# A change to a kernel

A Trainium2 kernel in raw Bass. Each change is traced through the code before it is run; then its result is given, and at the end why.

## The inputs

The reference program's inputs, by name, type and shape:

~~~text
x: float32 [3125, 48]
src: int32 [53125]
dst: int32 [53125]
edge_attr_40: float32 [53125, 40]
edge_weight: float32 [53125]
node_type_119: int32 [3125]
node_vec: float32 [3125]
L0_gnn_timestep: float32 [1]
L0_gnn_Wtm: float32 [128, 128]
L0_gnn_btm: float32 [128]
L0_gnn_W_in: float32 [48, 144]
L0_gnn_b_in: float32 [144]
L0_gnn_g_in: float32 [144]
L0_gnn_be_in: float32 [144]
L0_gnn_Wt1: float32 [128, 432]
L0_gnn_bt1: float32 [432]
L0_gnn_Wc1: float32 [144, 432]
L0_gnn_bc1: float32 [432]
L0_gnn_g1: float32 [432]
L0_gnn_be1: float32 [432]
L0_gnn_Wt2: float32 [128, 144]
L0_gnn_bt2: float32 [144]
L0_gnn_Wc2: float32 [432, 144]
L0_gnn_bc2: float32 [144]
L0_gnn_g2: float32 [144]
L0_gnn_be2: float32 [144]
L0_gnn_W_out: float32 [144, 48]
L0_gnn_b_out: float32 [48]
L0_gnn_g_out: float32 [48]
L0_gnn_be_out: float32 [48]
L1_gnn_W_self1: float32 [48, 48]
L1_gnn_W_neigh1: float32 [48, 48]
L1_gnn_b1: float32 [48]
L1_gnn_W_self2: float32 [48, 48]
L1_gnn_W_neigh2: float32 [48, 48]
L1_gnn_b2: float32 [48]
L3_gnn_W1: float32 [48, 40]
L3_gnn_b1: float32 [48]
L3_gnn_W2: float32 [48, 48]
L3_gnn_b2: float32 [48]
L3_gnn_emb: float32 [119, 32]
L3_gnn_adaptW: float32 [32, 32]
L3_gnn_gamma: float32 [48]
L3_gnn_beta: float32 [48]
~~~

## The kernel

This version passes the check below. Parts that the changes do not touch are left out, as marked.

~~~python
from contextlib import ExitStack
import numpy as np
import concourse.bass as bass
from concourse import mybir
F32 = mybir.dt.float32
F16 = mybir.dt.float16
I32 = mybir.dt.int32
ALU = mybir.AluOpType
ACT = mybir.ActivationFunctionType
AX = mybir.AxisListType.X
N, E, C, RBF, NEL, GD = 3125, 53125, 48, 40, 119, 32
P = 128
NT = -(-N // P)
NP = NT * P
TAIL = N - (NT - 1) * P
C3, C9 = 3 * C, 9 * C
C2P = 2 * C
EPS = 1e-5
LOW = 4096.0
WIN = 16
NWIN = -(-N // WIN)
NC = NWIN * WIN
CODE = 64
WCH = 4
NCHUNK = 4 * (-(-E // 512))
EP = NCHUNK * P
NB = NCHUNK // 4
QT = [6, 6, 6, 7]
QCOL = [0, 768, 1536, 2304]
QW = [768, 768, 768, NC - 2304]
QMAX = max(QW)
SW = 7 * P
M2, M3 = 4, 2
R2, R3 = C9 // M2, C3 // M3
HALF = NC // 2
SC = 7
SCW = NC // SC
HROW = C + GD + 2
CA = C + 1
def two_pi_parts():
    a = 6.28125
    b = float(np.float32(2 * np.pi - a))
    return a, b, float(2 * np.pi - a - b)
def build(nc, d, out):
    with ExitStack() as ctx:
        def sb(name, shape, dt):
            return ctx.enter_context(nc.sbuf_tensor(name, shape, dt))
        def sem(name):
            return ctx.enter_context(nc.semaphore(name))
        adj = sb("adj", [P, NT, NC], F16)
        big = sb("big", [P, 3600], F32)
        H = sb("H", [P, 7200], F16)
        S = sb("S", [P, 3, SW], F32)
        X = sb("X", [P, NT, C], F32)
# ... lines 55 to 58 left out
        dinv = sb("dinv", [P, NT], F32)
        rdeg = sb("rdeg", [P, NT], F32)
        nvec = sb("nvec", [P, NT], F32)
        rtot = sb("rtot", [P, NT], F32)
        stat = sb("stat", [P, 2, NT], F32)
        sq = sb("sq", [P, C3], F32)
# ... lines 65 to 72 left out
        ps = ctx.enter_context(nc.psum_tensor("ps", [P, 8, 512], F32))
        G_d = nc.dram_tensor("gate_edges", [NB, P, 4 * C], F32, kind="Internal").ap()
        E1_d = nc.dram_tensor("emb_src_edges", [NB, P, 4 * GD], F32, kind="Internal").ap()
        TN1_d = nc.dram_tensor("emb_nodes", [NP, GD], F32, kind="Internal").ap()
        HV_d = nc.dram_tensor("hv_nodes", [NP, HROW], F32, kind="Internal").ap()
        DI_d = nc.dram_tensor("dinv_row", [NP], F32, kind="Internal").ap()
        R2_d = nc.dram_tensor("relu2", [R2, M2, NC], F32, kind="Internal").ap()
        R3_d = nc.dram_tensor("relu3", [R3, M3, NC], F32, kind="Internal").ap()
        ID_d = nc.dram_tensor("identity", [P, P], F16, kind="Internal").ap()
        bigC3 = big[:, :].rearrange("p (t f) -> p t f", f=C3)
        hA = big[:, 0:1200].rearrange("p (t f) -> p t f", f=C)
        hT = big[:, 1200:2400].rearrange("p (t f) -> p t f", f=C)
        hY = big[:, 2400:3600].rearrange("p (t f) -> p t f", f=C)
        H1 = H[:, 0:2400].rearrange("p (t g h f) -> p t g h f", g=1, h=2, f=C)
# ... lines 87 to 108 left out
        ident16 = wreg[:, 1040:1104].bitcast(F16)
# ... lines 110 to 147 left out
        def late(words):
            nonlocal o1
            o1 += words
            return af[:, o1 - words:o1]
# ... lines 152 to 161 left out
        CB = {}
# ... lines 163 to 167 left out
        def col(nm, rows=P):
            a, w = CB[nm]
            return cols[0:rows, a:a + w]
        names = """in_small in_edges in_types in_x in_cw tables_tt tables_T t_onehot t_mm t_evac tn_stored
            consts ones_row c0_cmp c0_sum c0_ready keys_prep dve_step act_step pool_step
            t_emb t_mm1 t_rel t_mm2 bias_ready t_r
            key_ready onehots_built win_done win_evac
            attr_in0 attr_in1 z_done silu_done gate_done g_evac gstored0 gstored1 cw_ready
            pool_passed ones_ready deg_mm deg_row deg_tr rows_summed total_mm total_ready all_keys_ready all_onehots0 all_onehots1 all_used0 all_used1 all_step all_step_passed
            all_evac all_deg deg_col dinv_stored dinv_in
            var_ready std_ready h_scaled h_hi h_res h_ready spmm_done spmm_evac
            n1_done n1_evac nq_done nq_evac fe_done fe_evac r_stored bn_read
            bn_in bn_mm bn_cent bn_sq bn_aff
            w0_in w1_in w1_ready w2_in w3_in w4_in w5_in w6_in w7_in fold_t fold_mm fold_w ring0 ring1 ring2 ring3
            cv_done cv_evac tr_done tr_evac self_done self_evac
            ident_ready ident_kept flip_done flip_evac flip_cols adj_i adj_noi adj_t e1_in0 e1_in1 e1_got0 e1_got1 e1_st0 e1_st1
            hv_ready hv_stored late_in lcw_ready l_in0 l_in1 l_got0 l_got1 l_msg l_hi l_res l_lo l_oh l_mm
            agg_evac agg_mm out_ready out_done relu_in relu_out padz""".split()
        s = {n: sem(n) for n in names}
        class Chain:
            def __init__(self, eng, semaphore):
                self.eng, self.sem, self.n = eng, semaphore, 0
            def __call__(self, instruction):
                self.n += 1
                instruction.then_inc(self.sem, 1)
                self.eng.wait_ge(self.sem, self.n)
        block = ctx.enter_context(nc.Block())
        GCN_FEATURE = (1, 2)
        def turned(k):
            return dinv_q[0:C, 0:512] if k % 2 else S[0:C, 2, 0:512]
        GROUPS = [1, 3, 3, 1, 1, 1, 1, 1]
        UNIT0 = [4 * sum(GROUPS[:i]) for i in range(9)]
        NODE_ORDER = {3: 0, 4: 1, 5: 2, 6: 3, 7: 4}
        FLIPS = [(x, list(range(y, min(y + 4, x + 1)))) for x in range(NT) for y in range(0, x + 1, 4)]
        FLIP_COLS = [sum(any(y != x for y in ys) for x, ys in FLIPS[:k + 1]) for k in range(len(FLIPS))]
        PARTS = [(t, min(t + 5, NT)) for t in range(0, NT, 5)]
        NPART = len(PARTS)
        FE0 = {1: 0, 2: 4 * 2 * M2}
        def quarter_used(eng, i, q):
            if i == 0:
                eng.wait_ge(s["n1_done"], sum(QT[:q + 1]))
            elif i in GCN_FEATURE:
                eng.wait_ge(s["fe_done"], FE0[i] + 2 * (M2 if i == 1 else M3) * (q + 1))
            else:
                eng.wait_ge(s["nq_done"], 4 * NODE_ORDER[i] + q + 1)
        def bc(ap, n):
            return ap.broadcast_to(n)
        def pb(name, n=P):
            return d[name][None, :].broadcast_to([n, d[name].shape[0]])
# ... lines 217 to 225 left out
        def _(sp):
# ... lines 227 to 233 left out
            sp.dma_start(X[:, :, :], d["x"].rearrange("(t p) f -> p t f", p=P)).then_inc(s["in_x"], 16)
            sp.wait_ge(s["ident_ready"], 1)
            sp.dma_start(ID_d, ident16).then_inc(s["ident_kept"], 16)
            sp.wait_ge(s["padz"], 1)
            def load_attr(b, par):
                sp.wait_ge(s["silu_done"], b + 1)
                sp.dma_start(attr[:, par, :], d["edge_attr"][:, bass.ds(b * 512, 512)]).then_inc(s[f"attr_in{par}"], 16)
            def store_gate(b, par):
                sp.wait_ge(s["g_evac"], b + 3)
                sp.dma_start(G_d[bass.ds(b, 1), :, :].rearrange("o p f -> (o p) f"), gst[:, par, :]).then_inc(s[f"gstored{par}"], 16)
# ... lines 244 to 259 left out
            sp.wait_ge(s["deg_col"], 1)
            sp.dma_start(DI_d.rearrange("(t p) -> p t", p=P), dinv[:, :], allow_slow_non_contiguous=True).then_inc(s["dinv_stored"], 16)
            sp.wait_ge(s["dinv_stored"], 16)
            def dinv_quarter(i, q):
                k = 4 * (i - 1) + q
                if k:
                    sp.wait_ge(s["spmm_evac"], UNIT0[i] + 3 * q)
                sp.dma_start(dinv_q[:, 0:QW[q]], DI_d[None, QCOL[q]:QCOL[q] + QW[q]].broadcast_to([P, QW[q]])).then_inc(s["dinv_in"], 16)
            def store_relu(i, q, dram, rows, m):
                k0 = FE0[i] + 2 * m * (q + 1)
                sp.wait_ge(s["fe_evac"], k0)
                sp.dma_start(dram[:, :, QCOL[q]:QCOL[q] + QW[q]], rst[0:rows, 0:m, 0:QW[q]]).then_inc(s["r_stored"], 16)
            def ring_tiles(i, dram, rows, m):
                for t in range(NT):
                    k = NT * (i - 1) + t
                    if t >= 4:
                        sp.wait_ge(s["cv_done"], NT * (i - 1) + t - 3)
                    wd = min(P, NC - P * t)
                    slot = Sflat[0:rows, (t % 4) * 512:(t % 4) * 512 + m * P].rearrange("p (m n) -> p m n", m=m)
                    sp.dma_start(slot[:, :, 0:wd], dram[:, :, P * t:P * t + wd]).then_inc(s[f"ring{t % 4}"], 16)
# ... lines 280 to 288 left out
            sp.dma_start(w[0:R2, 0:M2 * C3].rearrange("p (m f) -> p m f", m=M2), d["Wc2"].rearrange("(m p) f -> p m f", m=M2)).then_inc(s["w2_in"], 16)
            sp.wait_ge(s["r_stored"], 64)
            ring_tiles(1, R2_d, R2, M2)
            for q in range(4):
                dinv_quarter(2, q)
                if q:
                    store_relu(2, q - 1, R3_d, R3, M3)
            store_relu(2, 3, R3_d, R3, M3)
            quarter_used(sp, 2, 3)
            sp.dma_start(w[0:R3, 0:M3 * C].rearrange("p (m f) -> p m f", m=M3), d["W_out"].rearrange("(m p) f -> p m f", m=M3)).then_inc(s["w3_in"], 16)
            for k, nm in enumerate(("b_out", "g_out", "be_out")):
                sp.dma_start(w[:, C3 + C * k:C3 + C * k + C], pb(nm)).then_inc(s["w3_in"], 16)
            sp.wait_ge(s["r_stored"], 128)
            ring_tiles(2, R3_d, R3, M3)
            sp.wait_ge(s["bn_aff"], 2)
            for k, nm in enumerate(("W_self1", "W_neigh1", "sb1", "W_self2", "W_neigh2", "sb2")):
                if nm[0] == "s":
                    sp.dma_start(w[:, C * k:C * k + C], pb(nm)).then_inc(s["w4_in"], 16)
                else:
                    sp.dma_start(w[0:C, C * k:C * k + C], d[nm]).then_inc(s["w4_in"], 16)
                    if "neigh" in nm:
                        sp.dma_start(w[C:C2P, C * k:C * k + C], d[nm]).then_inc(s["w4_in"], 16)
            sp.wait_ge(s["ident_kept"], 16)
            sp.dma_start(ident16, ID_d).then_inc(s["w4_in"], 16)
            sp.wait_ge(s["adj_t"], 1)
            for k, nm in enumerate(("gamma", "beta")):
                sp.dma_start(w[:, 512 + C * k:512 + C * k + C], pb(nm)).then_inc(s["w6_in"], 16)
            sp.dma_start(ldst, d["dst"]).then_inc(s["late_in"], 16)
            sp.dma_start(lsrc_i, d["src"]).then_inc(s["late_in"], 16)
            sp.dma_start(lcw, d["edge_weight"]).then_inc(s["late_in"], 16)
            for q in range(4):
                sp.wait_ge(s["hv_ready"], q + 1)
                t0, t1 = 6 * q, 6 * q + QT[q]
                sp.dma_start(HV_d[P * t0:P * t1, 0:C].rearrange("(t p) f -> p t f", p=P), hT[:, t0:t1, :]).then_inc(s["hv_stored"], 16)
            sp.wait_ge(s["e1_st0"], 16 * NB)
            sp.wait_ge(s["e1_st1"], 16 * NB)
            def load_late(b, par):
                sp.wait_ge(s["l_msg"], b + 1)
                sp.dma_start(lg[:, par, :, :].rearrange("p k f -> p (k f)"), G_d[bass.ds(b, 1), :, :].rearrange("o p f -> (o p) f")).then_inc(s[f"l_in{par}"], 16)
                sp.dma_start(le[:, par, :, :].rearrange("p k f -> p (k f)"), E1_d[bass.ds(b, 1), :, :].rearrange("o p f -> (o p) f")).then_inc(s[f"l_in{par}"], 16)
# ... lines 329 to 337 left out
        def _(pool):
# ... lines 339 to 348 left out
            def pair_keys(pair, slot):
# ... lines 350 to 358 left out
                pool.sem_inc(s["pool_passed"], 1)
                g.tensor_scalar(key[:, slot, 1, :, :], key[:, slot, 1, :, :], float(WIN), -1.0, ALU.min, ALU.max).then_inc(s["pool_step"], 1)
                pool.wait_ge(s["pool_step"], w + 2)
                for j in range(2):
# ... lines 363 to 367 left out
            def load_sources(b, par):
                pool.dma_start(e1ix[:, par, :], d["src"][:, bass.ds(b * 4, 4)]).then_inc(s[f"e1_in{par}"], 16)
            def gather_half(b, par, h, turn):
                if turn is not None:
                    pool.wait_ge(s[f"e1_st{h}"], turn)
                    pool.sem_inc(s["pool_passed"], 1)
                for k in range(2):
                    g.indirect_dma_start(out=e1st[:, h, k, :], out_offset=None, in_=TN1_d,
                                         in_offset=bass.IndirectOffsetOnAxis(ap=e1ix[:, par, 2 * h + k:2 * h + k + 1], axis=0)).then_inc(s[f"e1_got{h}"], 16)
            def store_half(b, h, turn):
                pool.wait_ge(s[f"e1_got{h}"], turn)
                pool.dma_start(E1_d[bass.ds(b, 1), :, 2 * GD * h:2 * GD * h + 2 * GD].rearrange("o p f -> (o p) f"),
                               e1st[:, h, :, :].rearrange("p k f -> p (k f)")).then_inc(s[f"e1_st{h}"], 16)
            def gather_batch(i, par, more=True):
                b = i * 2 + par
                pool.wait_ge(s[f"e1_in{par}"], i * 16 + 16)
                pool.sem_inc(s["pool_passed"], 1)
                first = isinstance(b, int) and b == 0
                gather_half(b, par, 0, None if first else b * 16)
                gather_half(b, par, 1, None if first else b * 16)
                store_half(b, 0, b * 32 + 32)
                store_half(b, 1, b * 32 + 32)
                if more:
                    load_sources(b + 2, par)
# ... lines 392 to 405 left out
            def gather_dst(b, par):
                pool.wait_ge(s["l_hi"], b + 1)
                g.tensor_copy(lix[:, par, :], ldst[:, bass.ds(b * 4, 4)]).then_inc(s["pool_step"], 1)
                pool.wait_ge(s["pool_step"], b + (NWIN + 1))
                pool.sem_inc(s["pool_passed"], 1)
                for k in range(4):
                    g.indirect_dma_start(out=lh[:, par, k, :], out_offset=None, in_=HV_d,
                                         in_offset=bass.IndirectOffsetOnAxis(ap=lix[:, par, k:k + 1], axis=0)).then_inc(s[f"l_got{par}"], 16)
# ... lines 414 to 417 left out
        def _(dve):
# ... lines 419 to 430 left out
            step(v.tensor_scalar(comb[:, :], comb[:, :], half[:, 0:1], None, ALU.mult))
            v.tensor_scalar(ident16, iota16, pidx[:, 0:1], None, ALU.is_equal).then_inc(s["ident_ready"], 1)
            dve.wait_ge(s["in_edges"], 48)
            step(v.tensor_copy(last_f, last_i))
# ... lines 435 to 447 left out
            A, B, D = two_pi_parts()
# ... lines 449 to 474 left out
            def cutoff(wd, k, r, m, act_at):
                step(v.tensor_scalar(k, wd, 1.0 / 12.0, 12582912.0, ALU.mult, ALU.add))
                step(v.tensor_scalar(k, k, -12582912.0, None, ALU.add))
                step(v.scalar_tensor_tensor(r, k, -12.0, wd, ALU.mult, ALU.add))
                step(v.tensor_scalar(k, r, -1.0, None, ALU.mult))
                step(v.tensor_tensor(r, r, k, ALU.max))
                step(v.tensor_scalar(r, r, float(-np.pi / 6), float(np.pi / 2), ALU.mult, ALU.add))
                v.tensor_scalar(m, wd, 6.0, 0.5, ALU.is_lt, ALU.mult).then_inc(s["cw_ready"], 1)
                dve.wait_ge(s["t_emb"], act_at)
                dve.wait_ge(s["cw_ready"], 1 if act_at == 2 else 2)
                step(v.tensor_scalar(r, r, 1.0, None, ALU.add))
                step(v.tensor_tensor(wd, r, m, ALU.mult))
# ... lines 487 to 498 left out
            def window_onehots(pair, slot, half_):
                w, par = pair * 2 + half_, half_
                if half_ == 0:
                    dve.wait_ge(s["key_ready"], pair + 1)
                dve.wait_ge(s["win_done"], w + 1)
                for k in range(WCH):
                    v.tensor_scalar(mov[:, par, k, :], iota_w, key[:, slot, 0, half_, k:k + 1], None, ALU.is_equal)
                    last = v.tensor_scalar(sta[:, par, k, :], iota16, key[:, slot, 2, half_, k:k + 1], None, ALU.is_equal)
                last.then_inc(s["onehots_built"], 1)
            def gate_out(b, par, turn):
                dve.wait_ge(s["gate_done"], b + 3)
                if not (isinstance(turn, int) and turn == 0):
                    dve.wait_ge(s[f"gstored{par}"], turn * 16)
                v.tensor_tensor(gst[:, par, :].rearrange("p (k f) -> p k f", k=4), ps[:, 4 + par, 0:4 * C].rearrange("p (k f) -> p k f", k=4),
                                bc(cw[:, bass.ds(b * 4, 4)].unsqueeze(2), [P, 4, C]), ALU.mult).then_inc(s["g_evac"], 1)
            def windows_and_gates(i):
                window_onehots(i * 2, 0, 0)
                window_onehots(i * 2, 0, 1)
                if not isinstance(i, int):
                    gate_out(i * 2 - 1, 1, i - 1)
                window_onehots(i * 2 + 1, 1, 0)
                window_onehots(i * 2 + 1, 1, 1)
                gate_out(i * 2, 0, i)
# ... lines 522 to 525 left out
            nsq = [0]
            def sqrt_of(a, n, rows=P, meanwhile=()):
                nsq[0] += 1
                v.tensor_copy(sq[0:rows, 0:n], a).then_inc(s["var_ready"], 1)
                for b in meanwhile:
                    gate_out(b, b % 2, b // 2)
                dve.wait_ge(s["std_ready"], nsq[0])
            def layernorm(out_h, tmp, positive=True, src=None, meanwhile=(), tiles=(0, NT)):
                t0, t1 = tiles
                n = t1 - t0
                src = (X[:, :, :] if src is None else src)[:, t0:t1, :]
                out_h, tmp = out_h[:, t0:t1, :], tmp[:, t0:t1, :]
                mean, var = stat[:, 0, t0:t1], stat[:, 1, t0:t1]
                step(v.tensor_reduce(mean, src, AX, ALU.add))
                step(v.tensor_scalar(mean, mean, 1.0 / C, None, ALU.mult))
                step(v.tensor_tensor(out_h, src, bc(mean.unsqueeze(2), [P, n, C]), ALU.subtract))
                step(v.tensor_tensor(tmp, out_h, out_h, ALU.mult))
                step(v.tensor_reduce(var, tmp, AX, ALU.add))
                step(v.tensor_scalar(var, var, 1.0 / C, EPS, ALU.mult, ALU.add))
                sqrt_of(var, n, meanwhile=meanwhile)
                step(v.reciprocal(var, sq[:, 0:n]))
                scale = bc(var.unsqueeze(2), [P, n, C])
                if positive:
                    step(v.scalar_tensor_tensor(out_h, out_h, 0.0, scale, ALU.max, ALU.mult))
                else:
                    step(v.tensor_tensor(out_h, out_h, scale, ALU.mult))
# ... lines 552 to 554 left out
            def read_degrees(step):
                step(v.memset(stat[:, 0, :], 0.0))
                step(v.tensor_copy(stat[:, 0, 0:NT - 1], ps[:, 7, 0:NT - 1]))
                step(v.tensor_copy(stat[0:NC - P * (NT - 1), 0, NT - 1:NT], ps[0:NC - P * (NT - 1), 7, NT - 1:NT]))
            dve.wait_ge(s["deg_tr"], 1)
            read_degrees(step)
            v.tensor_reduce(rowsum, stat[:, 0, :], AX, ALU.add).then_inc(s["rows_summed"], 1)
            for b in (NB - 4, NB - 3):
                gate_out(b, b % 2, b // 2)
# ... lines 564 to 568 left out
            with dve.If(missed > 0):
                dve.sem_inc(s["all_evac"], 1)
                with dve.Fori(0, NWIN) as w:
                    v.tensor_tensor(all_keys, dst_f, bc(wtab[:, bass.ds(w, 1)], [P, NCHUNK]), ALU.subtract).then_inc(s["all_keys_ready"], 1)
                    dve.wait_ge(s["all_keys_ready"], w * 3 + 1)
                    v.tensor_scalar(all_keys, all_keys, float(WIN), -1.0, ALU.min, ALU.max).then_inc(s["all_keys_ready"], 1)
                    dve.wait_ge(s["all_keys_ready"], w * 3 + 2)
                    v.tensor_tensor(all_keys, all_keys, hi_f, ALU.add).then_inc(s["all_keys_ready"], 1)
# ... lines 577 to 589 left out
                read_degrees(Chain(dve, s["all_step"]))
            def diagonal(op):
                for t in range(NT):
                    wd = min(P, NC - P * t)
                    i = v.tensor_tensor(adj[0:wd, t, P * t:P * t + wd], adj[0:wd, t, P * t:P * t + wd], ident16[0:wd, 0:wd], op)
                return i
            diagonal(ALU.add).then_inc(s["adj_i"], 1)
            step(v.tensor_scalar(stat[:, 1, :], stat[:, 0, :], 1.0, None, ALU.add))
            step(v.tensor_scalar(rdeg[:, :], stat[:, 0, :], 1.0, None, ALU.max))
            step(v.reciprocal(rdeg[:, :], rdeg[:, :]))
            sqrt_of(stat[:, 1, :], NT, meanwhile=(NB - 2, NB - 1))
            v.reciprocal(dinv[:, :], sq[:, 0:NT]).then_inc(s["deg_col"], 1)
            dve.wait_ge(s["deg_col"], 1)
            step(v.memset(Sflat[:, :], 0.0))
            nsplit = [0]
            def split(val, hview, scale=None, rest=None, relu=False, meanwhile=None):
                k = nsplit[0] = nsplit[0] + NPART
                k -= NPART
                rest = val if rest is None else rest
                def scaled(n):
                    if n == NPART:
                        return
                    a_, b_ = PARTS[n]
                    x_ = val[:, a_:b_, :]
                    if scale is None:
                        dve.sem_inc(s["h_scaled"], 1)
                    elif relu:
                        v.scalar_tensor_tensor(x_, x_, 0.0, bc(scale[:, a_:b_].unsqueeze(2), list(x_.shape)), ALU.max, ALU.mult).then_inc(s["h_scaled"], 1)
                    else:
                        v.tensor_tensor(x_, x_, bc(scale[:, a_:b_].unsqueeze(2), list(x_.shape)), ALU.mult).then_inc(s["h_scaled"], 1)
                scaled(0)
                for n, (a_, b_) in enumerate(PARTS):
                    scaled(n + 1)
                    if n == 0 and meanwhile is not None:
                        meanwhile()
                    if scale is not None:
                        dve.wait_ge(s["h_scaled"], k + n + 1)
                    dve.wait_ge(s["h_hi"], k + n + 1)
                    grouped = "p t (g f) -> p t g f"
                    v.tensor_tensor(rest[:, a_:b_, :].rearrange(grouped, f=C), val[:, a_:b_, :].rearrange(grouped, f=C), hview[:, a_:b_, :, 0, :],
                                    ALU.subtract).then_inc(s["h_res"], 1)
            def rows_of(region, k, w):
                return region[:, k * w:(k + 1) * w]
            def bn_nodes(k, val, F, gB, bB):
                dve.wait_ge(s["bn_mm"], 2 * k + 1)
                step(v.tensor_scalar(sq[:, 0:F], ps[:, 4, 0:F], 1.0 / N, None, ALU.mult))
                v.tensor_tensor(val, val, bc(sq[:, 0:F].unsqueeze(1), [P, NT, F]), ALU.subtract).then_inc(s["bn_cent"], 1)
                dve.wait_ge(s["bn_cent"], k + 1)
                dve.wait_ge(s["bn_mm"], 2 * k + 2)
                step(v.tensor_scalar(sq[:, 0:F], ps[:, 5, 0:F], 1.0 / N, EPS, ALU.mult, ALU.add))
                nsq[0] += 1
                dve.sem_inc(s["var_ready"], 1)
                dve.wait_ge(s["std_ready"], nsq[0])
                step(v.reciprocal(sq[:, 0:F], sq[:, 0:F]))
                step(v.tensor_tensor(sq[:, 0:F], sq[:, 0:F], gB, ALU.mult))
                step(v.tensor_tensor(val, val, bc(sq[:, 0:F].unsqueeze(1), [P, NT, F]), ALU.mult))
                step(v.tensor_tensor(val, val, bc(bB.unsqueeze(1), [P, NT, F]), ALU.add))
                dve.sem_inc(s["bn_aff"], 1)
# ... lines 648 to 662 left out
            def out_degree(t):
                v.tensor_reduce(rtot[:, t:t + 1], adj[:, t, :], AX, ALU.add)
# ... lines 665 to 681 left out
            def stats_of(i, q, rows, m):
                hw = QW[q] // 2
                for c in range(2):
                    for mi in range(m):
                        k = FE0[i] + (2 * q + c) * m + mi
                        dve.wait_ge(s["fe_evac"], k + 1)
                        n = min(hw, N - QCOL[q] - c * hw)
                        v.bn_stats(bnst[0:rows, mi, 2 * q + c, :], rst[0:rows, mi, c * hw:c * hw + n]).then_inc(s["bn_read"], 1)
# ... lines 690 to 730 left out
            v.memset(Sflat[:, :], 0.0).then_inc(s["w1_ready"], 1)
            def node_quarters(i, fn):
                for q in range(4):
                    k = 4 * NODE_ORDER[i] + q
                    dve.wait_ge(s["nq_done"], k + 1)
                    n, t0 = QT[q], 6 * q
                    fn(ps[:, 4 + q % 2, 0:n * C].rearrange("p (t f) -> p t f", f=C), t0, n)
                    dve.sem_inc(s["nq_evac"], 1)
            def out_conv(p_, t0, n):
                step(v.tensor_tensor(hY[:, t0:t0 + n, :], p_, bc(dinv[:, t0:t0 + n].unsqueeze(2), [P, n, C]), ALU.mult))
                step(v.tensor_tensor(hY[:, t0:t0 + n, :], hY[:, t0:t0 + n, :], bc(wreg[:, C3:C3 + C].unsqueeze(1), [P, n, C]), ALU.add))
            node_quarters(3, out_conv)
            bn_nodes(1, hY, C, wreg[:, C3 + C:C3 + 2 * C], wreg[:, C3 + 2 * C:C3 + 3 * C])
            step(v.scalar_tensor_tensor(X[:, :, :], hY, 0.0, X[:, :, :], ALU.max, ALU.add))
            dve.wait_ge(s["w4_in"], 144)
            layernorm(hA, hT)
            split(hA, H1, rest=hT, meanwhile=lambda: diagonal(ALU.subtract).then_inc(s["adj_noi"], 1))
            step(v.tensor_scalar(wreg[0:C2P, C:2 * C], wreg[0:C2P, C:2 * C], half[0:C2P, 0:1], None, ALU.mult))
            step(v.tensor_scalar(wreg[0:C2P, 4 * C:5 * C], wreg[0:C2P, 4 * C:5 * C], half[0:C2P, 0:1], None, ALU.mult))
            step(v.tensor_copy(wreg[:, 288:416], ident16))
            dve.sem_inc(s["w1_ready"], 1)
            def self_term(layer, bB):
                for j in range(7):
                    k = 7 * layer + j
                    n = min(4, NT - 4 * j)
                    dve.wait_ge(s["tr_done"], k + 1)
                    v.tensor_copy(turned(k)[:, 0:n * P], ps[0:C, 4 + k % 2, 0:n * P]).then_inc(s["tr_evac"], 1)
                    dve.wait_ge(s["self_done"], k + 1)
                    v.tensor_tensor(hY[:, 4 * j:4 * j + n, :], ps[:, 6 + k % 2, 0:n * C].rearrange("p (t f) -> p t f", f=C),
                                    bc(bB.unsqueeze(1), [P, n, C]), ALU.add).then_inc(s["self_evac"], 1)
                dve.wait_ge(s["self_evac"], 7 * layer + 7)
            def sage(dst, relu):
                def fn(p_, t0, n):
                    a = hT[:, t0:t0 + n, :]
                    step(v.tensor_tensor(a, p_, bc(rdeg[:, t0:t0 + n].unsqueeze(2), [P, n, C]), ALU.mult))
                    step(v.tensor_tensor(a, a, hY[:, t0:t0 + n, :], ALU.add))
                    if relu:
                        step(v.tensor_scalar(dst[:, t0:t0 + n, :], a, 0.0, None, ALU.max))
                    else:
                        step(v.tensor_tensor(dst[:, t0:t0 + n, :], dst[:, t0:t0 + n, :], a, ALU.add))
                return fn
            self_term(0, wreg[:, 2 * C:3 * C])
            node_quarters(4, sage(hA, True))
            split(hA, H1, rest=hT)
            self_term(1, wreg[:, 5 * C:6 * C])
            node_quarters(5, sage(X, False))
            layernorm(hA, hT)
            for k, (x, ys) in enumerate(FLIPS):
                dve.wait_ge(s["flip_done"], k + 1)
                ys = [y for y in ys if y != x]
                if not ys:
                    continue
                n, wx = len(ys), min(P, NC - P * x)
                src_ = ps[:, 4 + k % 4, 0:n * 64].bitcast(F16).rearrange("p (j c) -> p j c", j=n)[:, :, 0:wx]
                v.tensor_copy(adj[:, ys[0]:ys[0] + n, P * x:P * x + wx], src_).then_inc(s["flip_cols"], 1)
            dve.wait_ge(s["flip_cols"], FLIP_COLS[-1])
            step(v.tensor_scalar(stat[:, 1, :], rtot[:, :], 1.0, None, ALU.max))
            sqrt_of(stat[:, 1, :], NT)
            step(v.reciprocal(dinv[:, :], sq[:, 0:NT]))
            split(hA, H1, dinv, meanwhile=lambda: diagonal(ALU.add).then_inc(s["adj_t"], 1))
            def light(dst, add):
                def fn(p_, t0, n):
                    a = hT[:, t0:t0 + n, :]
                    step(v.tensor_tensor(a, p_, bc(dinv[:, t0:t0 + n].unsqueeze(2), [P, n, C]), ALU.mult))
                    if add:
                        step(v.tensor_tensor(dst[:, t0:t0 + n, :], dst[:, t0:t0 + n, :], a, ALU.add))
                    else:
                        step(v.tensor_copy(dst[:, t0:t0 + n, :], a))
                return fn
# ... lines 800 to 805 left out
            step(v.scalar_tensor_tensor(combA, wreg[0:2 * CA, 288 + CA:288 + 2 * CA], 1.0 / LOW, wreg[0:2 * CA, 288:288 + CA], ALU.mult, ALU.add))
            def light_end(p_, t0, n):
                light(X, True)(p_, t0, n)
                layernorm(hA, hT, tiles=(t0, t0 + n))
                v.tensor_tensor(hT[:, t0:t0 + n, :], hA[:, t0:t0 + n, :], bc(nvec[:, t0:t0 + n].unsqueeze(2), [P, n, C]), ALU.mult).then_inc(s["hv_ready"], 1)
            node_quarters(7, light_end)
            dve.wait_ge(s["consts"], 5)
# ... lines 813 to 815 left out
            def message(b, par, first):
# ... lines 817 to 827 left out
                dve.wait_ge(s["dve_step"], n0 + 3)
                v.tensor_tensor(lm[:, par, :, :], lg[:, par, :, :], bc(la[:, par, :].unsqueeze(2), [P, 4, C]), ALU.add).then_inc(s["dve_step"], 1)
                dve.wait_ge(s["dve_step"], n0 + 4)
                v.tensor_tensor(lm[:, par, :, :], lm[:, par, :, :], lh[:, par, :, 0:C], ALU.mult).then_inc(s["l_msg"], 1)
                for k in range(2, 4):
                    ins = v.tensor_scalar(ohn[:, par, k, :], iota_n, lsrc[:, bass.ds(b * 4 + k, 1)], None, ALU.is_equal)
                dve.wait_ge(s["l_hi"], b + 3)
                v.tensor_tensor(lm[:, par, :, :], lm[:, par, :, :], lmh[:, par, :, 0, 0:C], ALU.subtract).then_inc(s["l_res"], 1)
            with dve.Fori(0, NB // 2) as i:
                message(i * 2, 0, False)
# ... lines 838 to 854 left out
        def _(act):
# ... lines 856 to 866 left out
            def evac_window(w, par):
                act.wait_ge(s["win_done"], w + 3)
                a.activation(adj[:, :, bass.ds(w * WIN, WIN)], ps[:, par, 0:NT * WIN].rearrange("p (s x) -> p s x", x=WIN),
                             ACT.Copy).then_inc(s["win_evac"], 1)
            def gate_silu(b, par):
                act.wait_ge(s["z_done"], b + 1)
                act.wait_ge(s["gate_done"], b + 1)
                a.activation(silu[0:C, par, :], ps[0:C, 2 + par, :], ACT.Silu, bias=b1c).then_inc(s["silu_done"], 1)
            def four_windows(i):
                gate_silu(i * 2, 0)
                evac_window(i * 4, 0)
                evac_window(i * 4 + 1, 1)
                gate_silu(i * 2 + 1, 1)
                evac_window(i * 4 + 2, 0)
                evac_window(i * 4 + 3, 1)
# ... lines 882 to 893 left out
            nsq = [0]
            def sqrt_served(n, rows=P):
                nsq[0] += 1
                act.wait_ge(s["var_ready"], nsq[0])
                a.activation(sq[0:rows, 0:n], sq[0:rows, 0:n], ACT.Sqrt).then_inc(s["std_ready"], 1)
            sqrt_served(NT)
            for b in range(NB - 4, NB):
                gate_silu(b, b % 2)
            nsplit = [0]
            def split(val, hview, rest=None):
                k = nsplit[0]
                nsplit[0] += NPART
                rest = val if rest is None else rest
                def high(n):
                    if n == NPART:
                        return
                    a_, b_ = PARTS[n]
                    act.wait_ge(s["h_scaled"], k + n + 1)
                    a.activation(hview[:, a_:b_, :, 0, :], val[:, a_:b_, :].rearrange("p t (g f) -> p t g f", f=C), ACT.Copy).then_inc(s["h_hi"], 1)
                high(0)
                for n, (a_, b_) in enumerate(PARTS):
                    high(n + 1)
                    act.wait_ge(s["h_res"], k + n + 1)
                    a.activation(hview[:, a_:b_, :, 1, :], rest[:, a_:b_, :].rearrange("p t (g f) -> p t g f", f=C), ACT.Copy, scale=LOW).then_inc(s["h_ready"], 1)
            def evac_quarters(i, serve=None):
                for q in range(4):
                    u = UNIT0[i] + q
                    act.wait_ge(s["spmm_done"], u + 1)
                    if q >= 2:
                        quarter_used(act, i, q - 2)
                    bank, hw = 2 * (u % 2), QW[q] // 2
                    a.activation(S[0:C2P, q % 2, 0:QW[q]].rearrange("p (c w) -> p c w", c=2), ps[0:C2P, bank:bank + 2, 0:hw],
                                 ACT.Copy).then_inc(s["spmm_evac"], 1)
                    if serve and q:
                        serve(QT[q - 1])
            def bn_square(k, val, out_sq):
                act.wait_ge(s["bn_cent"], k + 1)
                a.activation(out_sq, val, ACT.Square).then_inc(s["bn_sq"], 1)
                sqrt_served(val.shape[2])
            def relu_blocks(i, rows, m, bias):
                for q in range(4):
                    hw = QW[q] // 2
                    if q or i > 1:
                        act.wait_ge(s["r_stored"], 16 * (4 * (i - 1) + q))
                        act.wait_ge(s["bn_read"], FE0[i] + 2 * m * q)
                    for c in range(2):
                        for mi in range(m):
                            k = FE0[i] + (2 * q + c) * m + mi
                            act.wait_ge(s["fe_done"], k + 1)
                            a.activation(rst[0:rows, mi, c * hw:(c + 1) * hw], ps[0:rows, 4 + k % 4, 0:hw], ACT.Relu,
                                         bias=bias[0:rows, mi:mi + 1]).then_inc(s["fe_evac"], 1)
# ... lines 945 to 955 left out
            sqrt_served(M3, R3)
            split(hA, H1)
            act.wait_ge(s["w1_ready"], 4)
            evac_quarters(3)
            bn_square(1, hY, Hf1)
            sqrt_served(NT)
            split(hA, H1, hT)
            evac_quarters(4)
            split(hA, H1, hT)
            evac_quarters(5)
            sqrt_served(NT)
            for k, (x, ys) in enumerate(FLIPS):
                act.wait_ge(s["flip_done"], k + 1)
                wx = min(P, NC - P * x)
                w = min(P * len(ys), NC - P * ys[0])
                a.activation(adj[0:wx, x, P * ys[0]:P * ys[0] + w], ps[0:wx, k % 4, 0:256].bitcast(F16)[:, 0:w],
                             ACT.Copy).then_inc(s["flip_evac"], 1)
            sqrt_served(NT)
            split(hA, H1)
            evac_quarters(6)
            split(hA, H1)
            act.wait_ge(s["cw_ready"], 2)
            a.activation(cw_t[1], cw_t[1], ACT.Sin).then_inc(s["t_emb"], 1)
            evac_quarters(7, sqrt_served)
            sqrt_served(QT[3])
            act.sem_inc(s["l_hi"], 2)
            def parts(b, par):
                act.wait_ge(s["l_msg"], b + 3)
                act.wait_ge(s["l_mm"], b + 1)
                a.activation(lmh[:, par, :, :, C], lh[:, par, :, C + GD:HROW], ACT.Copy)
                a.activation(lmh[:, par, :, 0, 0:C], lm[:, par, :, :], ACT.Copy).then_inc(s["l_hi"], 1)
                act.wait_ge(s["l_res"], b + 3)
                a.activation(lmh[:, par, :, 1, 0:C], lm[:, par, :, :], ACT.Copy, scale=LOW).then_inc(s["l_lo"], 1)
# ... lines 989 to 997 left out
        def _(pe):
# ... lines 999 to 1026 left out
            def window(w, par):
                pe.wait_ge(s["onehots_built"], w + 4)
                pe.wait_ge(s["win_evac"], w + 1)
                for k in range(WCH):
                    ins = mm(ps[:, par, 0:NT * WIN], sta[:, par, k, :], mov[:, par, k, :], start=(k == 0), stop=(k == WCH - 1))
                ins.then_inc(s["win_done"], 1)
            def gate_hidden(b, par):
                pe.wait_ge(s[f"attr_in{par}"], (b - par) * 8 + 16)
                pe.wait_ge(s["silu_done"], b + 1)
                mm(ps[:, 2 + par, :], w1t, attr[:, par, :], start=True, stop=True).then_inc(s["z_done"], 1)
            def gate_product(b, par):
                pe.wait_ge(s["silu_done"], b + 3)
                pe.wait_ge(s["g_evac"], b + 1)
                for k in range(4):
                    ins = mm(ps[:, 4 + par, C * k:C * k + C], silu[:, par, P * k:P * k + P], w2b, start=True, stop=True)
                ins.then_inc(s["gate_done"], 1)
            def four_windows(i):
                gate_hidden(i * 2, 0)
                window(i * 4, 0)
                window(i * 4 + 1, 1)
                gate_product(i * 2, 0)
                gate_hidden(i * 2 + 1, 1)
                window(i * 4 + 2, 0)
                window(i * 4 + 3, 1)
                gate_product(i * 2 + 1, 1)
            def sum_degrees(c, ks):
                if 0 in ks:
                    pe.wait_ge(s["win_evac"], (c + 1) * (4 * SC) + 2)
                    pe.wait_ge(s["deg_row"], c + 1)
                for k in ks:
                    ins = mm(ps[0:1, 6, 0:SCW], ones16[:, 0:1], adj[:, k, bass.ds(c * SCW, SCW)], start=(k == 0), stop=(k == NT - 1))
                if NT - 1 in ks:
                    ins.then_inc(s["deg_mm"], 1)
# ... lines 1060 to 1066 left out
            def gates(b):
                for fn in (gate_hidden, gate_product):
                    fn(b, 0)
                    fn(b + 1, 1)
# ... lines 1071 to 1084 left out
            with pe.If(missed > 0):
                pe.sem_inc(s["all_used0"], 1)
                pe.sem_inc(s["all_used1"], 1)
                def all_groups(w, g, first=False, last=False):
                    for slot in range(2):
                        pe.wait_ge(s[f"all_onehots{slot}"], w * (NB // 2) + g + 1)
                        for k in range(WCH):
                            ins = mm(ps[:, 0, 0:NT * WIN], sta[:, slot, k, :], mov[:, slot, k, :], start=(first and slot + k == 0), stop=(last and slot == 1 and k == WCH - 1))
                        ins.then_inc(s[f"all_used{slot}"], 1)
# ... lines 1094 to 1100 left out
                def degrees(t, wd=P):
                    for k in range(NT):
                        ins = mm(ps[0:wd, 7, bass.ds(t, 1)], adj[:, k, bass.ds(t * P, wd)], ones16[:, 0:1], start=(k == 0), stop=(k == NT - 1))
                    return ins
                with pe.Fori(0, NT - 1) as t:
                    degrees(t)
                degrees(NT - 1, NC - P * (NT - 1)).then_inc(s["all_deg"], 1)
            pe.wait_ge(s["adj_i"], 1)
            pe.wait_ge(s["g_evac"], NB + 2)
            def spmm(i, q, gi, hview, midway=None):
# ... lines 1111 to 1114 left out
                for t in range(NT):
                    if q == 0 and gi == 0 and t % 5 == 0:
                        pe.wait_ge(s["h_ready"], NPART * i + t // 5 + 1)
                    if t == 10 and midway is not None:
                        midway()
# ... lines 1120 to 1124 left out
            def conv1_tiles(q):
                pe.wait_ge(s["spmm_evac"], q + 1)
                for j in range(QT[q]):
                    t = 6 * q + j
                    if t == 0:
                        pe.wait_ge(s["w1_ready"], 1)
                    if t >= 4:
                        pe.wait_ge(s["n1_evac"], t - 3)
                    ins = mm(ps[:, 4 + t % 4, 0:C3], S[0:C2P, q % 2, P * j:P * j + P], wreg[0:C2P, 0:C3], start=True, stop=True)
                    ins.then_inc(s["n1_done"], 1)
            def bn_sums(k, val, sqv, F, evac_sem, evac_n):
                pe.wait_ge(evac_sem, evac_n)
                on = wreg[:, 576:704] if k == 0 else wreg[:, 288:416]
                for part, bank in ((0, 4), (1, 5)):
                    if part:
                        pe.wait_ge(s["bn_sq"], k + 1)
                    x_ = sqv if part else val
                    for t in range(NT):
                        r = P if t < NT - 1 else TAIL
                        ins = mm(ps[:, bank, 0:F], on[0:r, :], x_[0:r, t, :], start=(t == 0), stop=(t == NT - 1))
                    ins.then_inc(s["bn_mm"], 1)
            for q in range(4):
                spmm(0, q, 0, H1, (lambda: conv1_tiles(q - 1)) if q else None)
            conv1_tiles(3)
            bn_sums(0, bigC3, HfC3, C3, s["n1_evac"], NT)
            def feature_blocks(i, q, rows, m, wv):
                pe.wait_ge(s["spmm_evac"], UNIT0[i] + 3 * q + 3)
                if q == 0:
# ... lines 1153 to 1163 left out
            def feature_conv(i, rows, m, wv):
                for q in range(4):
                    spmm(i, q, 0, H3)
                    if q:
                        feature_blocks(i, q - 1, rows, m, wv)
                    spmm(i, q, 1, H3)
                    spmm(i, q, 2, H3)
                feature_blocks(i, 3, rows, m, wv)
# ... lines 1172 to 1193 left out
            def node_tiles(i, q, wv):
                k = 4 * NODE_ORDER[i] + q
                pe.wait_ge(s["spmm_evac"], UNIT0[i] + q + 1)
                if k >= 2:
                    pe.wait_ge(s["nq_evac"], k - 1)
                for j in range(QT[q]):
                    ins = mm(ps[:, 4 + q % 2, C * j:C * j + C], S[0:C2P, q % 2, P * j:P * j + P], wv, start=True, stop=True)
                ins.then_inc(s["nq_done"], 1)
            def node_conv(i, wv, meanwhile=None):
                for q in range(4):
                    spmm(i, q, 0, H1, (lambda: node_tiles(i, q - 1, wv)) if q else None)
                    if q == 0 and meanwhile is not None:
                        meanwhile()
                node_tiles(i, 3, wv)
            node_conv(3, comb[0:C2P, :])
            bn_sums(1, hY, Hf1, C, s["nq_evac"], 4)
            def self_product(layer, wv):
# ... lines 1211 to 1213 left out
                def transposes(j):
                    k = 7 * layer + j
                    if k >= 2:
                        pe.wait_ge(s["self_evac"], k - 1)
                    for t in range(4 * j, min(4 * j + 4, NT)):
                        ins = nc.tensor.transpose(ps[0:C, 4 + k % 2, P * (t % 4):P * (t % 4) + P], hA[:, t, :], idf)
                    ins.then_inc(s["tr_done"], 1)
                transposes(0)
                for j in range(7):
# ... lines 1223 to 1228 left out
                    ins.then_inc(s["self_done"], 1)
            pe.wait_ge(s["adj_noi"], 1)
            node_conv(4, wreg[0:C2P, C:2 * C], lambda: self_product(0, wreg[0:C, 0:C]))
            node_conv(5, wreg[0:C2P, 4 * C:5 * C], lambda: self_product(1, wreg[0:C, 3 * C:4 * C]))
            pe.wait_ge(s["nq_evac"], 12)
            id16 = ident16
            for k, (x, ys) in enumerate(FLIPS):
                if k >= 4:
                    pe.wait_ge(s["flip_evac"], k - 3)
                    if FLIP_COLS[k - 4]:
                        pe.wait_ge(s["flip_cols"], FLIP_COLS[k - 4])
                wx = min(P, NC - P * x)
                rows_ = ps[:, k % 4, 0:256].bitcast(F16)
                cols_ = ps[:, 4 + k % 4, 0:256].bitcast(F16)
                for j, y in enumerate(ys):
                    if y != x:
                        nc.tensor.transpose(cols_[:, P * j:P * j + P], adj[:, x, P * y:P * y + P], id16)
                    ins = nc.tensor.transpose(rows_[0:wx, P * j:P * j + P], adj[:, y, P * x:P * x + wx], id16)
                ins.then_inc(s["flip_done"], 1)
            pe.wait_ge(s["flip_evac"], len(FLIPS))
            pe.wait_ge(s["adj_t"], 1)
            node_conv(6, comb[0:C2P, :])
            node_conv(7, comb[0:C2P, :])
            def scatter(b, par, first, last):
                pe.wait_ge(s["l_res"], b + 3)
                pe.wait_ge(s["l_lo"], b + 1)
                for k in range(4):
                    for c in range(SC):
                        ins = mm(ps[0:2 * CA, c, 0:SCW], lmh[:, par, k, :, :].rearrange("p h f -> p (h f)"), ohn[:, par, k, c * SCW:(c + 1) * SCW],
                                 start=(first and k == 0), stop=(last and k == 3))
                ins.then_inc(s["l_mm"], 1)
# ... lines 1260 to 1271 left out
def kernel(**x):
    import concourse.bacc as _bacc
    from concourse.bass_utils import run_bass_kernel_spmd as _run
    def arr(name):
        return np.asarray(x[name])
    def by_chunk(a, fill):
        full = np.full(EP, fill, a.dtype)
        full[:E] = a
        return np.ascontiguousarray(full.reshape(NCHUNK, P).T)
    def by_tile(a):
        full = np.zeros(NP, a.dtype)
        full[:N] = a
        return np.ascontiguousarray(full.reshape(NT, P).T)
    def by_block(a, m):
        return np.ascontiguousarray(a.reshape(m, -1).T)
# ... lines 1287 to 1315 left out
    for name, a in ins.items():
        a = np.ascontiguousarray(a)
        arrays["in_" + name] = a
        aps[name] = nc.dram_tensor("in_" + name, a.shape, mybir.dt.from_np(a.dtype), kind="ExternalInput").ap()
    out = nc.dram_tensor("out_0", [N, C], F32, kind="ExternalOutput").ap()
# ... lines 1321 to 1324 left out
~~~

## The check

Each version is built for the chip and then run in the instruction-level simulator with its race detector on. The run must end, and the outputs must be finite and agree with the reference within bounds. A version can fail by a data race, a semaphore race, a deadlock, NaN or inf, wrong values, a read of memory that it has not written, or a refusal by the build. The simulator fills memory that was never written with NaN and refuses most reads of bytes that still belong to an earlier tile. The race detector takes semaphore waits and drains, with what follows from them, as order. Queue order serves between TensorE's matmuls and transposes, except in the row-tile case below; on another engine it does not order a compute instruction's write after an earlier compute instruction's read, whatever the distance. It also counts as data races, when nothing orders them, two engines on one PSUM bank and 32-partition quadrant, reads included; two matmuls from different row tiles of one tiling mode into one bank and quadrant; and two Pool instructions in which different Q7 cores both read or both write the same 16 partitions, the cores being counted from each operand's start partition. A wait on an engine's compute instruction covers its earlier compute instructions. Most reads of SBUF or PSUM bytes last written under another tensor's name are refused, padding included.

## Change 1, to the kernel above

~~~diff
--- before.py
+++ after.py
@@ -180,7 +180,7 @@
             bn_in bn_mm bn_cent bn_sq bn_aff
             w0_in w1_in w1_ready w2_in w3_in w4_in w5_in w6_in w7_in fold_t fold_mm fold_w ring0 ring1 ring2 ring3
             cv_done cv_evac tr_done tr_evac self_done self_evac
-            ident_ready ident_kept flip_done flip_evac flip_cols adj_i adj_noi adj_t e1_in0 e1_in1 e1_got0 e1_got1 e1_st0 e1_st1
+            ident_ready ident_kept ident_in flip_done flip_evac flip_cols adj_i adj_noi adj_t e1_in0 e1_in1 e1_got0 e1_got1 e1_st0 e1_st1
             hv_ready hv_stored late_in lcw_ready l_in0 l_in1 l_got0 l_got1 l_msg l_hi l_res l_lo l_oh l_mm
             agg_evac agg_mm out_ready out_done relu_in relu_out padz""".split()
         s = {n: sem(n) for n in names}
@@ -295,6 +295,8 @@
                     store_relu(2, q - 1, R3_d, R3, M3)
             store_relu(2, 3, R3_d, R3, M3)
             quarter_used(sp, 2, 3)
+            sp.wait_ge(s["ident_kept"], 16)
+            sp.dma_start(ident16, ID_d).then_inc(s["ident_in"], 16)
             sp.dma_start(w[0:R3, 0:M3 * C].rearrange("p (m f) -> p m f", m=M3), d["W_out"].rearrange("(m p) f -> p m f", m=M3)).then_inc(s["w3_in"], 16)
             for k, nm in enumerate(("b_out", "g_out", "be_out")):
                 sp.dma_start(w[:, C3 + C * k:C3 + C * k + C], pb(nm)).then_inc(s["w3_in"], 16)
@@ -308,8 +310,6 @@
                     sp.dma_start(w[0:C, C * k:C * k + C], d[nm]).then_inc(s["w4_in"], 16)
                     if "neigh" in nm:
                         sp.dma_start(w[C:C2P, C * k:C * k + C], d[nm]).then_inc(s["w4_in"], 16)
-            sp.wait_ge(s["ident_kept"], 16)
-            sp.dma_start(ident16, ID_d).then_inc(s["w4_in"], 16)
             sp.wait_ge(s["adj_t"], 1)
             for k, nm in enumerate(("gamma", "beta")):
                 sp.dma_start(w[:, 512 + C * k:512 + C * k + C], pb(nm)).then_inc(s["w6_in"], 16)
@@ -633,8 +633,9 @@
             def bn_nodes(k, val, F, gB, bB):
                 dve.wait_ge(s["bn_mm"], 2 * k + 1)
                 step(v.tensor_scalar(sq[:, 0:F], ps[:, 4, 0:F], 1.0 / N, None, ALU.mult))
-                v.tensor_tensor(val, val, bc(sq[:, 0:F].unsqueeze(1), [P, NT, F]), ALU.subtract).then_inc(s["bn_cent"], 1)
-                dve.wait_ge(s["bn_cent"], k + 1)
+                for a_, b_ in PARTS:
+                    v.tensor_tensor(val[:, a_:b_, :], val[:, a_:b_, :], bc(sq[:, 0:F].unsqueeze(1), [P, b_ - a_, F]), ALU.subtract).then_inc(s["bn_cent"], 1)
+                dve.wait_ge(s["bn_cent"], NPART * (k + 1))
                 dve.wait_ge(s["bn_mm"], 2 * k + 2)
                 step(v.tensor_scalar(sq[:, 0:F], ps[:, 5, 0:F], 1.0 / N, EPS, ALU.mult, ALU.add))
                 nsq[0] += 1
@@ -740,11 +741,13 @@
                 step(v.tensor_tensor(hY[:, t0:t0 + n, :], p_, bc(dinv[:, t0:t0 + n].unsqueeze(2), [P, n, C]), ALU.mult))
                 step(v.tensor_tensor(hY[:, t0:t0 + n, :], hY[:, t0:t0 + n, :], bc(wreg[:, C3:C3 + C].unsqueeze(1), [P, n, C]), ALU.add))
             node_quarters(3, out_conv)
+            dve.wait_ge(s["ident_in"], 16)
+            diagonal(ALU.subtract).then_inc(s["adj_noi"], 1)
             bn_nodes(1, hY, C, wreg[:, C3 + C:C3 + 2 * C], wreg[:, C3 + 2 * C:C3 + 3 * C])
             step(v.scalar_tensor_tensor(X[:, :, :], hY, 0.0, X[:, :, :], ALU.max, ALU.add))
-            dve.wait_ge(s["w4_in"], 144)
             layernorm(hA, hT)
-            split(hA, H1, rest=hT, meanwhile=lambda: diagonal(ALU.subtract).then_inc(s["adj_noi"], 1))
+            split(hA, H1, rest=hT)
+            dve.wait_ge(s["w4_in"], 128)
             step(v.tensor_scalar(wreg[0:C2P, C:2 * C], wreg[0:C2P, C:2 * C], half[0:C2P, 0:1], None, ALU.mult))
             step(v.tensor_scalar(wreg[0:C2P, 4 * C:5 * C], wreg[0:C2P, 4 * C:5 * C], half[0:C2P, 0:1], None, ALU.mult))
             step(v.tensor_copy(wreg[:, 288:416], ident16))
@@ -772,9 +775,15 @@
             self_term(0, wreg[:, 2 * C:3 * C])
             node_quarters(4, sage(hA, True))
             split(hA, H1, rest=hT)
+            step(v.tensor_scalar(stat[:, 1, :], rtot[:, :], 1.0, None, ALU.max))
+            sqrt_of(stat[:, 1, :], NT)
+            step(v.reciprocal(dinv[:, :], sq[:, 0:NT]))
             self_term(1, wreg[:, 5 * C:6 * C])
-            node_quarters(5, sage(X, False))
-            layernorm(hA, hT)
+            def sage_end(p_, t0, n):
+                sage(X, False)(p_, t0, n)
+                layernorm(hA, hT, tiles=(t0, t0 + n))
+            node_quarters(5, sage_end)
+            split(hA, H1, dinv)
             for k, (x, ys) in enumerate(FLIPS):
                 dve.wait_ge(s["flip_done"], k + 1)
                 ys = [y for y in ys if y != x]
@@ -784,10 +793,8 @@
                 src_ = ps[:, 4 + k % 4, 0:n * 64].bitcast(F16).rearrange("p (j c) -> p j c", j=n)[:, :, 0:wx]
                 v.tensor_copy(adj[:, ys[0]:ys[0] + n, P * x:P * x + wx], src_).then_inc(s["flip_cols"], 1)
             dve.wait_ge(s["flip_cols"], FLIP_COLS[-1])
-            step(v.tensor_scalar(stat[:, 1, :], rtot[:, :], 1.0, None, ALU.max))
-            sqrt_of(stat[:, 1, :], NT)
-            step(v.reciprocal(dinv[:, :], sq[:, 0:NT]))
-            split(hA, H1, dinv, meanwhile=lambda: diagonal(ALU.add).then_inc(s["adj_t"], 1))
+            dve.wait_ge(s["flip_evac"], len(FLIPS))
+            diagonal(ALU.add).then_inc(s["adj_t"], 1)
             def light(dst, add):
                 def fn(p_, t0, n):
                     a = hT[:, t0:t0 + n, :]
@@ -927,8 +934,9 @@
                     if serve and q:
                         serve(QT[q - 1])
             def bn_square(k, val, out_sq):
-                act.wait_ge(s["bn_cent"], k + 1)
-                a.activation(out_sq, val, ACT.Square).then_inc(s["bn_sq"], 1)
+                for n, (a_, b_) in enumerate(PARTS):
+                    act.wait_ge(s["bn_cent"], NPART * k + n + 1)
+                    a.activation(out_sq[:, a_:b_, :], val[:, a_:b_, :], ACT.Square).then_inc(s["bn_sq"], 1)
                 sqrt_served(val.shape[2])
             def relu_blocks(i, rows, m, bias):
                 for q in range(4):
@@ -962,16 +970,16 @@
             split(hA, H1, hT)
             evac_quarters(4)
             split(hA, H1, hT)
-            evac_quarters(5)
             sqrt_served(NT)
+            evac_quarters(5, sqrt_served)
+            sqrt_served(QT[3])
+            split(hA, H1)
             for k, (x, ys) in enumerate(FLIPS):
                 act.wait_ge(s["flip_done"], k + 1)
                 wx = min(P, NC - P * x)
                 w = min(P * len(ys), NC - P * ys[0])
                 a.activation(adj[0:wx, x, P * ys[0]:P * ys[0] + w], ps[0:wx, k % 4, 0:256].bitcast(F16)[:, 0:w],
                              ACT.Copy).then_inc(s["flip_evac"], 1)
-            sqrt_served(NT)
-            split(hA, H1)
             evac_quarters(6)
             split(hA, H1)
             act.wait_ge(s["cw_ready"], 2)
@@ -1136,10 +1144,10 @@
                 pe.wait_ge(evac_sem, evac_n)
                 on = wreg[:, 576:704] if k == 0 else wreg[:, 288:416]
                 for part, bank in ((0, 4), (1, 5)):
-                    if part:
-                        pe.wait_ge(s["bn_sq"], k + 1)
                     x_ = sqv if part else val
                     for t in range(NT):
+                        if part and t % 5 == 0:
+                            pe.wait_ge(s["bn_sq"], NPART * k + t // 5 + 1)
                         r = P if t < NT - 1 else TAIL
                         ins = mm(ps[:, bank, 0:F], on[0:r, :], x_[0:r, t, :], start=(t == 0), stop=(t == NT - 1))
                     ins.then_inc(s["bn_mm"], 1)
~~~

### Trace

1. Hunks in order.
 - A semaphore `ident_in` is declared.
 - SP reloads `ident16` (`wreg[:, 1040:1104]`) right after `quarter_used(sp, 2, 3)`, on `ident_in`; the old reload on `w4_in` goes, with its `ident_kept` wait.
 - `bn_nodes` centres in 5 parts, so `bn_cent` gains 5 per call.
 - `diagonal(ALU.subtract)` moves before `bn_nodes(1, ...)`; the `w4_in` wait becomes 128 and moves below the split.
 - The `rtot` to `dinv` computation moves before `self_term(1)`. Layer 5's layernorm goes per quarter, and `split(hA, H1, dinv)` moves before FLIPS.
 - `diagonal(ALU.add)` follows FLIPS behind a `flip_evac` wait.
 - ACT squares in 5 parts, serves the roots in a new order, and splits before FLIPS.
 - PE waits on `bn_sq` per 5 tiles.

2. Reload counts. `w4_in` now receives W_self1, W_neigh1 twice, sb1, W_self2, W_neigh2 twice and sb2: 8 DMAs, 128. The DVE wait is 128, the full total, so every transfer has landed. `ident_in` gets 16 from one DMA and is waited at 16. The Trainium skill's DMA page says only the full increment means the data has landed; both waits ask for exactly that.

3. Can the earlier reload overwrite bytes still in use? Before it stand `store_relu(2, 3, ...)`, waiting for `fe_evac` = 16 + 2·2·4 = 32, and `quarter_used(sp, 2, 3)`, waiting for `fe_done` = 32. All layer-2 feature matmuls and ReLUs are therefore finished. The printed later wreg columns are 0:96, 144:288 and 288:416, then 512:608; none meets 1040:1104. Whether a fold uses those columns later sits in left-out lines (fold, folded), so nothing is inferred. `ident_kept` is still waited before the DRAM copy is read.

4. Moved subtraction. Does PE still read `adj` with the identity? `node_quarters(3, out_conv)` waits `nq_done` through 4, and `node_tiles(3, 3)` is the last matmul group after all spmm(3). Matmuls complete in program order, so those reads are over. `bn_sums(1)` reads hY, Hf1 and the ones in `wreg[:, 288:416]`, not `adj`, and `node_conv(4)` sits behind `adj_noi` = 1. Earlier DVE reads of `adj` are covered by the waited `step` calls in `out_conv`. The operand `ident16` is ordered by `ident_in`.

5. Centring parts. PARTS is (0,5),(5,10),(10,15),(15,20),(20,25), so NPART = 5. For k = 0, `bn_cent` runs 1 to 5 and ACT waits 1..5; `bn_sq` runs 1 to 5 and PE waits at t = 0,5,10,15,20 for 1..5. For k = 1 all of these are 6..10. DVE waits `bn_cent` 5 or 10 before rewriting `sq`, so the five broadcast reads of `sq` are done. PE's sums of uncentred `val` are done, since DVE first waits `bn_mm` 2k+1. ACT writes squares into H only after that, hence after spmm's reads. PE's bank 5 is read by DVE only after `bn_mm` 2k+2, while the earlier read of bank 4 is a waited step. Slices `[:, a_:b_, :]` match the broadcast `[P, 5, F]`.

6. Later `w4_in` wait. The layernorm and split above it read X, hA and hT, not wreg. The weight halving and the copy to `wreg[:, 288:416]` follow the wait; PE's use of 288:416 as ones ended at `bn_mm` = 4. The following `w1_ready` increment remains. PE's waits in self_product are partly left out.

7. Early `dinv`. `rtot` has no writer in the contiguous printed code between the old and the new position, so it is already written. Old readers of `dinv` (`out_conv`) are waited steps; the store to DI_d was waited on by SP before the feature layers. Layer 4 uses `rdeg`. `stat` and `sq` are rewritten with waits at each step. What else could still want old `dinv`? The later printed uses are the layer-6 split and `light`, which want the new one.

8. Root order. DVE after layer 5's split: one NT root, then four quarter roots of 6, 6, 6, 7. ACT after its split: `sqrt_served(NT)`, then `evac_quarters(5, sqrt_served)` serving QT[0..2] at q = 1,2,3, then QT[3]. The sequences agree in order and width.

9. Is there a cycle in layer 5? NODE_ORDER[5] = 2, so k = 8..11. `node_tiles` at q = 2 waits `nq_evac` 9, which needs the layernorm of quarter 0, so ACT must serve 6 columns after evacuating q = 1. That evacuation needs spmm(5,1), whose midway `node_tiles(0)` needs `nq_evac` 7, from layer 4. At q = 3, ACT waits `quarter_used` nq_done 10, from `node_tiles(1)` inside spmm(5,2). The last tiles wait `nq_evac` 10, from quarter 1, served after the evacuation of q = 2. No cycle. `self_term(1)` needs only PE's self product, behind spmm(5,0), and the new root before it is served by ACT beforehand.

10. Buffers there. Layernorm writes hA quarter by quarter; PE's transposes of hA are finished because `self_term` waits `tr_done` 14. It uses hT as scratch, where `sage`'s waited addition has consumed it. ACT's low-part reads of hT precede `h_ready`, hence the spmm and `nq_done`.

11. Early layer-6 split. ACT overwrites H1 after `h_scaled`, which follows `nq_done` 12, so spmm(5) is done. hA is scaled part by part with waits on `h_scaled` and `h_hi`. DVE and ACT both split before FLIPS, so neither waits on the other in flips; PE meanwhile fills row banks 0–3 and column banks 5–7 and pauses. PE's flips begin at `nq_evac` 12, so banks 4 and 5 are free of DVE reads, and banks 0–3 were evacuated before `node_tiles(5, 3)`.

12. Diagonal add. The old order came through the split's `h_hi` behind ACT's flip copies. Is it lost? `dve.wait_ge(s["flip_evac"], len(FLIPS))` replaces it: ACT's writes of the diagonal blocks, and PE's reads before them, are complete. `flip_cols` covers DVE's own copies. `adj_t` then releases PE and SP, no earlier in DVE's work than before. The last tile is 64 by 64, as 3136 − 3072 = 64.

13. Weighing. No printed line leaves an access unordered, a count short or a cycle. The riskiest new access is the identity's early overwrite of wreg columns, closed for feature work by `quarter_used(sp, 2, 3)` and the `fe_evac` wait; the left-out fold lines are the residue. Next is the diagonal add, closed by the `flip_evac` wait. The version is expected to pass.

Verdict before the run: it passes the check (chance of passing: 86 in 100).

### Result

The version passed the check.

## Why change 1 passed

A near version failed with a data race:

~~~text
RaceCondition: Single-core race (core 0)
READ(adj) without proper synchronization with prior op WRITE(adj) which is Activation instruction #567, but this READ is only synchronized with Activation instructions through #563.
Prior Instruction I-3835 : ACT Activation wait:S[flip_done]>=91 out=[dt.float16@adj_set+78336:[[78400, 64], [1, 64]]] in=[dt.float16@ps_set+2048:[[8192, 64], [1, 64]], 0, 1, 0] func=ActivationFunctionType.Copy  update:S[flip_evac]++1
Current Instruction I-2411 : DVE TensorTensor out=[dt.float16@adj_set+78336:[[78400, 64], [1, 64]]] in=[dt.float16@adj_set+78336:[[78400, 64], [1, 64]], dt.float16@wreg_set+2080:[[2592, 64], [1, 64]]] op=AluOpType.add  update:S[adj_t]++1
~~~

From that version to this one (the hunks that bear on the fault; 4 others are left out):

~~~diff
--- before.py
+++ after.py
@@ -792,4 +794,5 @@
                 v.tensor_copy(adj[:, ys[0]:ys[0] + n, P * x:P * x + wx], src_).then_inc(s["flip_cols"], 1)
             dve.wait_ge(s["flip_cols"], FLIP_COLS[-1])
+            dve.wait_ge(s["flip_evac"], len(FLIPS))
             diagonal(ALU.add).then_inc(s["adj_t"], 1)
             def light(dst, add):
~~~

The easiest break is the identity add after the flips. In the starting kernel `diagonal(ALU.add)` was the `meanwhile` of `split(hA, H1, dinv, ...)`, and ACT ran that split after its flip copies. The split calls its `meanwhile` before its first `h_hi` wait, so `h_hi` did not order the add. DVE's root before the split (`std_ready`) was served after the flip copies, and that wait put ACT's writes to `adj` ahead of the add. The change runs both split and root before FLIPS, on DVE and on ACT, so that order goes. `flip_cols` counts only DVE's own copies, and `flip_done` counts PE's transposes.

The line that restores the order is `dve.wait_ge(s["flip_evac"], len(FLIPS))`. FLIPS has 91 entries, so it covers ACT's last copy, the 64 by 64 block of tile 24.

The near version lacks that line. Its message names this pair: the ACT Activation I-3835, waiting `S[flip_done]>=91` and updating `flip_evac`, against the DVE TensorTensor I-2411 with `op=AluOpType.add`, updating `adj_t`, both at `adj_set+78336`. DVE was synchronised with ACT only through #563, while the write is #567. The rule, that a write and a later read on another engine need a semaphore wait, comes from the check and the message; the Trainium skill likewise makes engines independent unless a semaphore joins them.

On a chip. No chip run of this version is shown, and a pass in the simulator leaves that open.

The trace in hindsight. The forecast was right. Step 12 decided it: it asked whether the order "through the split's `h_hi`" was lost and closed it with the `flip_evac` wait. Its account of the old order is false: `meanwhile` ran before the split's `h_hi` wait, so only the root's `std_ready` wait gave that order. Step 3's counts are also false: FE0[2] is 4·2·4 = 32, so `fe_evac` and `fe_done` are waited at 48, not 32; its conclusion stands, since 48 is the full total. Its column list omits 96:144 (`sb1`), which does not meet 1040:1104 either. Recounted: `w4_in` 8 × 16 = 128; `fe_evac` and `fe_done` 32 + 16 = 48; `bn_cent` and `bn_sq` 5 then 10; `nq_evac` 7, 9, 10; `tr_done` 14; last block 3136 − 3072 = 64.

Step 13 ranked the identity reload first and the diagonal add second; the near run shows the add as the place that fails without its wait. Step 3 left the fold lines open, and step 6 the waits in `self_product`; the pass settles both for the simulator. Step 7 spoke for the contiguous printed code only.

To carry over. When a split or root exchange between two engines is moved ahead of a loop, list which writes of that loop were ordered only through its semaphores, and check that a wait still covers each of them before the next access, for example one on the writer's own count or on a later compute instruction of its engine.
